# A change to a kernel

A Trainium2 kernel in Tile for eight cores. Each change is traced through the code before it is run; then its result is given, and at the end why.

## The inputs

From the reference program:

~~~python
kernel_name = 'mk_adj_ffn_d1_adj_r2_de0d4d'
~~~

The reference program's inputs, by name, type and shape, before any split over the cores:

~~~text
x: bfloat16 [4096, 128]
adj: bfloat16 [4096, 4096]
L0_gnn_neigh_W: bfloat16 [128, 128]
L0_gnn_lin_W: bfloat16 [128, 256]
L0_ffn_ln1_w: bfloat16 [128]
L0_ffn_ln2_w: bfloat16 [128]
L0_ffn_wq: bfloat16 [128, 128]
L0_ffn_wk: bfloat16 [64, 128]
L0_ffn_wv: bfloat16 [64, 128]
L0_ffn_wo: bfloat16 [128, 128]
L0_ffn_router_w: bfloat16 [8, 128]
L0_ffn_w1: bfloat16 [8, 341, 128]
L0_ffn_w2: bfloat16 [8, 128, 341]
L0_ffn_w3: bfloat16 [8, 341, 128]
~~~

## The kernel

This version passes the check below. Parts that the changes do not touch are left out, as marked.

~~~python
import numpy as np
from contextlib import ExitStack
import concourse.bass as bass
import concourse.tile as tile
from concourse import mybir
from concourse.masks import make_identity
BF = mybir.dt.bfloat16
F32 = mybir.dt.float32
FR = mybir.dt.float32r
I32 = mybir.dt.int32
ACTF = mybir.ActivationFunctionType
OP = mybir.AluOpType
AX = mybir.AxisListType
N = 4096
C = 128
NT = 512
HD = 32
NE = 8
HID = 341
GROUPS = [list(range(8))]
SUB = [(0, 114), (114, 114), (228, 113)]
def input_shard_spec():
    return {}
def _tables():
# ... lines 25 to 29 left out
    for r in range(8):
        cs[r, :, 0, :] = np.tile(cos[r::8].T, (4, 1))
        cs[r, :, 1, :] = np.tile(sin[r::8].T, (4, 1))
# ... lines 33 to 40 left out
def kernel(tc, ins, outs):
# ... lines 42 to 48 left out
    def rsqrt(pool, v, n, tag):
        y = pool.tile([128, n], F32, tag=tag + "y", name=tag + "y")
        nc.gpsimd.tensor_tensor(y[:], v, mhalf[0][:, 0:n], op=OP.pow)
        return y
    mhalf = []
    with ExitStack() as es:
        cp = es.enter_context(tc.sbuf_pool(name="const", bufs=1))
        wk_ = es.enter_context(tc.sbuf_pool(name="work", bufs=2))
        ident = cp.tile([128, 128], BF, name="ident")
        ident32 = cp.tile([128, 128], F32, name="ident32")
        fold = cp.tile([128, 64], BF, name="fold")
        maskf = cp.tile([128, 19], F32, name="maskf")
        ln1 = cp.tile([128, 1], BF, name="ln1")
        ln2 = cp.tile([128, 1], BF, name="ln2")
        ln1f = cp.tile([128, 1], F32, name="ln1f")
        ln2f = cp.tile([128, 1], F32, name="ln2f")
        W1T = cp.tile([128, NE * HID + 1], BF, name="W1T")
        W3T = cp.tile([128, NE * HID + 1], BF, name="W3T")
        W2T = cp.tile([114, 24, C], BF, name="W2T")
        adjw = cp.tile([128, 512], BF, name="adjw")
        WoA = cp.tile([64, 4, 130], F32, name="WoA")
        RwT = cp.tile([128, 8], F32, name="RwT")
        Qst = cp.tile([97, 4, 2, 304], FR, name="Qst")
        snd = [cp.tile([128, 384], FR, name=f"snd{i}") for i in range(2)]
        x1 = cp.tile([128, 4, C], F32, name="x1")
        xnr = cp.tile([128, 4, C], F32, name="xnr")
        KG = [cp.tile([128, 8, 384], FR, name="KG")] * 2
# ... lines 76 to 78 left out
        nw = gpe.tile([128, C], BF, name="nw")
        lw = gpe.tile([128, 2 * C], BF, name="lw")
        wq = gpe.tile([128, C], BF, name="wq")
        wkv = gpe.tile([128, C], BF, name="wkv")
        wo = gpe.tile([128, C], BF, name="wo")
        rw = gpe.tile([8, C], BF, name="rw")
        xo = gpe.tile([128, 4, C], BF, name="xo")
        WqT = gpe.tile([128, 2, C], FR, name="WqT")
        WkT = gpe.tile([128, 2, C], FR, name="WkT")
        WvT = gpe.tile([128, C], FR, name="WvT")
        L1T = gpe.tile([128, C], F32, name="L1T")
        L2T = gpe.tile([128, C], F32, name="L2T")
        nwc = gpe.tile([128, C], F32, name="nwc")
        MM = gpe.tile([128, 129], F32, name="MM")
        cs = gpe.tile([128, 2, NT], F32, name="cs")
        w1n = gpe.tile([128, 22, C], BF, name="w1n")
        w3n = gpe.tile([128, 22, C], BF, name="w3n")
        w2n = gpe.tile([128, NE, HID + 1], BF, name="w2n")
        xzf = gpe.tile([128, 4, C], F32, name="xzf")
        fo = gpe.tile([128, 4, C], F32, name="fo")
        foS = gpe.tile([128, 4, C], FR, name="foS")
        foT = gpe.tile([128, 4, C], F32, name="foT")
        fA = gae.tile([128, 32, C], FR, name="fA")
        adj_t = [gae.tile([128, N], BF, name=f"adj{b}") for b in range(4)]
# ... lines 103 to 105 left out
        mhalf.append(cp.tile([128, 4], F32, name="mhalf"))
# ... lines 107 to 109 left out
        def load_adj(b):
            for hf in range(2):
                nc.sync.dma_start(
                    out=adj_t[b][:, 2048 * hf:2048 * hf + 2048],
                    in_=adjv[bass.ds(pid, 1), b, :, 2048 * hf:2048 * hf + 2048].rearrange("o p j -> (o p) j"))
# ... lines 115 to 123 left out
        gate = gpe.tile([1, 4], F32, name="gate")
        nwl = gpe.tile([128, 1], F32, name="nwl")
# ... lines 126 to 129 left out
        chk = cp.tile([128, 20], F32, name="chk")
        ones1 = cp.tile([128, 1], F32, name="ones1")
        flag = cp.tile([1, 1], I32, name="flag")
# ... lines 133 to 141 left out
        st = gpe.tile([128, 4, 6], F32, name="st")
# ... lines 143 to 145 left out
        dm = gpe.tile([128, 4], F32, name="dm")
        mean = gpe.tile([128, 4], F32, name="mean")
        var = gpe.tile([128, 4], F32, name="var")
# ... lines 149 to 155 left out
        rs = gpe.tile([128, 4], F32, name="rs")
        rh = gpe.tile([128, 4], F32, name="rh")
        rt = gpe.tile([128, 4], F32, name="rt")
        nc.vector.tensor_scalar(rh[:], var[:], -0.5, None, op0=OP.mult)
        nc.vector.tensor_scalar(rs[:].bitcast(I32), var[:].bitcast(I32), -0.5, float(0x5F3759DF), op0=OP.mult, op1=OP.add)
        for _ in range(2):
# ... lines 162 to 191 left out
        bankf = [lambda: ppe.tile([128, 512], F32, tag="mi", name="mi", bufs=3),
                 lambda: ppe.tile([128, 1024], BF, tag="tr", name="tr", bufs=3)]
        def bank():
            return bankf[0]()
        def trbank():
            return bankf[1]()
        ats = {}
        nev = [0]
        def T(P, g, i):
            if i == 0:
                ats[P, g] = gae.tile([128, 8, 2, 128], FR, tag="at", name="at", bufs=5)
# ... lines 203 to 208 left out
            src = pt[:].rearrange("p (a b) -> p a b", a=8)
            if P == 0 and nev[0] % 2 == 1:
                nc.vector.tensor_copy(at[:, :, i, :], src)
            else:
# ... lines 213 to 215 left out
        def M(P, g):
            if g == 0:
                pAs[P] = ppe.tile([128, 512], F32, tag="A", name="pA", bufs=2)
            at = ats.pop((P, g))
            for m in range(8):
                k = 8 * g + m
                nc.tensor.matmul(pAs[P][:, 0:256], lhsT=fA[:, k, :], rhs=at[:, m].rearrange("p i t -> p (i t)"),
                                 start=(k == 0), stop=(k == 31))
        def smalls1():
            p = trbank()
            nc.tensor.transpose(p[:, 0:128], lw[:, 0:128], ident[:])
            nc.tensor.transpose(p[:, 128:256], lw[:, 128:256], ident[:])
            nc.scalar.copy(L1T[:], p[:, 0:128])
            nc.scalar.copy(L2T[:], p[:, 128:256])
            pm = bank()
            nc.tensor.matmul(pm[:, 0:128], lhsT=nwc[:], rhs=L2T[:], start=True, stop=True)
            nc.scalar.copy(MM[:, 0:128], pm[:, 0:128])
        def smalls2():
# ... lines 234 to 249 left out
        def smalls3():
            p = trbank()
            nc.tensor.transpose(p[:, 0:128], wo[:], ident[:])
            nc.tensor.transpose(p[0:128, 128:136], rw[:], ident[0:8, 0:8])
            for h in range(4):
                nc.scalar.copy(WoA[0:32, h, 0:128], p[32 * h:32 * h + 32, 0:128])
            nc.scalar.copy(RwT[:], p[:, 128:136])
        def ownf1():
            p = bank()
            for b in range(4):
                nc.tensor.transpose(p[:, 128 * b:128 * b + 128], fo[:, b, :], ident32[:])
            nc.scalar.copy(foT[:].rearrange("p b c -> p (b c)"), p[:])
        def ownf2():
            pz = bank()
            for b in range(4):
                nc.tensor.matmul(pz[:, 128 * b:128 * b + 128], lhsT=foT[:, b, :], rhs=L1T[:], start=True, stop=True)
            nc.vector.tensor_tensor(xzf[:].rearrange("p b c -> p (b c)"), xo[:].rearrange("p b c -> p (b c)"), pz[:], op=OP.add)
        ATs = {}
        def evac_A(P):
            ATs[P] = wk_.tile([128, 2, 128], F32, tag="AT", name="AT")
            nc.vector.tensor_copy(ATs[P][:].rearrange("p i t -> p (i t)"), pAs.pop(P)[:, 0:256])
        xnf = {}
        def chain(P, qfirst):
            bs = (2 * P, 2 * P + 1)
            AT = ATs[P]
            pz = bank()
            pzv = pz[:].rearrange("p (i w) -> p i w", i=2)
            for i in range(2):
                nc.tensor.matmul(pzv[:, i, 0:129], lhsT=AT[:, i, :], rhs=MM[:], start=True, stop=True)
            rd = wk_.tile([128, 2], F32, tag="rd", name="rd")
            nc.vector.tensor_scalar(rd[:], pzv[:, :, 128], 1.0, None, op0=OP.add)
            nc.vector.reciprocal(rd[:], rd[:])
            s6 = wk_.tile([128, 2, 6], F32, tag="s6", name="s6")
            mv = wk_.tile([128, 2, 2], F32, tag="mv", name="mv")
            va = wk_.tile([128, 2, 2], F32, tag="va", name="va")
# ... lines 285 to 291 left out
            nc.vector.tensor_scalar(va[:, 1, :], mv[:, :, 1], 1.0 + 1e-6, 1e-11, op0=OP.mult, op1=OP.add)
            yield
            r2 = rsqrt(wk_, va[:].rearrange("p a b -> p (a b)"), 4, "rb")
            ops = []
            hb = wk_.tile([128, 2, C], F32, tag="hb", name="hb")
# ... lines 297 to 302 left out
            else:
                for f in ops:
                    f()
                    yield
            def xn():
                for i, b in enumerate(bs):
                    nc.gpsimd.tensor_scalar(xnr[:, b, :], x1[:, b, :], mv[:, i, 0:1], r2[:, i:i + 1], op0=OP.subtract, op1=OP.mult)
            xnf[P] = xn
            yield
            p = bank()
            for i in range(2):
                nc.tensor.transpose(p[:, 128 * i:128 * i + 128], hb[:, i, :], ident32[:])
            hT = wk_.tile([128, 2, 256], FR, tag="hT", name="hT")
# ... lines 316 to 318 left out
            def proj(dst, w):
                for l in range(2):
                    nc.tensor.matmul(dst, lhsT=w, rhs=hT[:, l, :], start=(l == 0), stop=(l == 1))
            yield
            tb = slice(256 * P, 256 * P + 256)
            def kpart():
# ... lines 325 to 332 left out
                t1 = wk_.tile([128, 256], F32, tag="t1", name="t1", bufs=1)
                t2 = wk_.tile([128, 256], F32, tag="t2", name="t2", bufs=1)
# ... lines 335 to 343 left out
            def qpart():
# ... lines 345 to 348 left out
                q1 = wk_.tile([128, 256], F32, tag="q1", name="q1", bufs=1)
                q2 = wk_.tile([128, 256], F32, tag="q2", name="q2", bufs=1)
                qh = wk_.tile([128, 256], FR, tag="qh", name="qh", bufs=1)
                yield
                nc.vector.tensor_tensor(q1[:], pqv[:, 0, :], cs[:, 0, tb], op=OP.mult)
                yield
                nc.vector.tensor_tensor(q2[:], pqv[:, 1, :], cs[:, 1, tb], op=OP.mult)
                yield
                nc.vector.tensor_tensor(q1[:], q1[:], q2[:], op=OP.add)
                yield
                nc.vector.tensor_copy(qh[:], q1[:])
                for h in range(4):
# ... lines 361 to 364 left out
                    else:
                        for k in range(2):
                            nc.sync.dma_start(out=Qst[32 * k:32 * k + 32, h, P, 0:256].bitcast(F32), in_=qh[hs, :].bitcast(F32))
                yield
                for h in range(4):
                    hs = slice(32 * h, 32 * h + 32)
                    nc.vector.tensor_tensor(Qst[64:96, h, P, 0:256], q1[hs, :], qh[hs, :].bitcast(F32), op=OP.subtract)
                    yield
            for f in ((qpart, kpart) if qfirst else (kpart, qpart)):
                r = f()
                if r is not None:
                    yield from r
                else:
                    yield
        wprep = []
        wcopy = [nc.scalar.copy]
        for (t, TT) in ((w1n, W1T), (w3n, W3T)):
            for g in range(3):
                def f(t=t, TT=TT, g=g):
                    nk = min(8, 22 - 8 * g)
                    pw = trbank()
                    for m in range(nk):
                        nc.tensor.transpose(pw[:, 124 * m:124 * m + 124], t[0:124, 8 * g + m, :], ident[0:124, 0:124])
                    dst = TT[:, 0:NE * HID].rearrange("c (p k) -> c k p", k=22)[:, 8 * g:8 * g + nk, :]
                    wcopy[0](dst, pw[:, 0:124 * nk].rearrange("c (k p) -> c k p", p=124))
                wprep.append(f)
        for g in range(3):
            def f(g=g):
                pw = trbank()
                for m in range(8):
                    u = 8 * g + m
                    e, j = divmod(u, 3)
                    o, n = SUB[j]
                    nc.tensor.transpose(pw[0:114, 128 * m:128 * m + 128], w2n[:, e, o:o + 114], ident[:])
                wcopy[0](W2T[:, 8 * g:8 * g + 8, :].rearrange("p a b -> p (a b)"), pw[0:114, :])
            wprep.append(f)
        def gather(i):
            with tc.collective(replica_groups=GROUPS, shared_outs=[KG[i][:]], sems=1) as cc:
                (recv,) = cc.sems
                inc = cc.remote_dma_broadcast_einops(KG[i][:], snd[i][:], remote_sem=recv,
                                                     repeat="R p f -> S p R f")
                cc.wait_inc(recv, inc, acquire=[KG[i][:]])
        man = tc.manual_schedule(engines={mybir.EngineType.PE})
        man.__enter__()
        for g in range(4):
            T(0, g, 0)
        smalls1()
        for g in range(4):
            T(0, g, 1)
        ownf1()
        smalls2()
        M(0, 0)
        M(0, 1)
        M(0, 2)
        T(1, 0, 0)
        M(0, 3)
        evac_A(0)
        ownf2()
        T(1, 1, 0)
        ch = chain(0, False)
        next(ch)
        next(ch)
        T(1, 2, 0)
        T(1, 3, 0)
        T(1, 0, 1)
        T(1, 1, 1)
        M(1, 0)
        next(ch)
        T(1, 2, 1)
        next(ch)
        M(1, 1)
        T(1, 3, 1)
        gather(0)
        next(ch)
        xnf[0]()
        smalls3()
        M(1, 2)
        M(1, 3)
        man.__exit__(None, None, None)
        man = tc.manual_schedule(engines={mybir.EngineType.PE, mybir.EngineType.DVE, mybir.EngineType.Activation,
                                          mybir.EngineType.Pool})
        man.__enter__()
        for _ in range(4):
            next(ch)
        evac_A(1)
        next(ch)
        next(ch)
        pp.__exit__(None, None, None)
        ga.__exit__(None, None, None)
        ap_ = es.enter_context(tc.sbuf_pool(name="att", bufs=1, side="right", reuse_waits="tile"))
        Vst = ap_.tile([128, 32, 2, 64], FR, name="Vst")
        KV = ap_.tile([97, 2, 32, 128], FR, name="KV")
        VR = ap_.tile([128, 16, 128], BF, name="VR")
        nc.gpsimd.memset(Vst[:, :, :, 32:64].bitcast(F32), 1.0)
        def relayout(i, c0, c1, e0, e1):
            for g in range(2):
                kvcopy(i, g, c0, c1, e0, e1)
        def kvcopy(i, g, c0, c1, e0, e1):
            src = KG[i][:, :, 0:256].rearrange("p r (c i) -> p c r i", i=16)
            kd = KV[:, g, 16 * i:16 * i + 16, :].rearrange("p c (r i) -> p c r i", i=16)
            e0(kd[0:64, c0:c1], src[64 * g:64 * g + 64, c0:c1])
            e1(kd[64:96, c0:c1], src[64 * g:64 * g + 32, c0:c1])
        def vlayout(i, eng):
            vs = KG[i][:, :, 256:384].bitcast(BF).rearrange("p r (c i) -> p c r i", i=16)
            vd = VR[:].rearrange("p c (r i) -> p c r i", i=16)
            eng(vd, vs)
        al = es.enter_context(tc.sbuf_pool(name="attL", bufs=1, reuse_waits="tile"))
        every = [[al.tile([128, 8, C], BF, name=f"every{i}{b}") for b in range(2)] for i in range(2)]
        scale = float(1.0 / np.sqrt(np.float32(HD)))
        acc = [al.tile([128, 2, C], F32, name=f"acc{i}") for i in range(2)]
        acp = [al.tile([128, 2, C], F32, name=f"acp{i}") for i in range(2)]
        flatT = [al.tile([128, 256], BF, name=f"flatT{i}") for i in range(2)]
        wgt = [al.tile([128, 2, 8], F32, name=f"wgt{i}") for i in range(2)]
        olT = [al.tile([64, 4, 256], F32, name=f"olT{i}") for i in range(2)]
        msks = [al.tile([128, 2, 8], F32, name=f"msk{i}") for i in range(2)]
        ths = [al.tile([128, 2, 8], F32, name=f"th{i}") for i in range(2)]
        lgs = [al.tile([128, 2, 8], F32, name=f"lg{i}") for i in range(2)]
        x2s = [al.tile([128, 2, C], F32, name=f"x2{i}") for i in range(2)]
        def post_z(hf, b, alloc):
            x2 = x2s[hf]
            rl = chk[:, 8 * hf:8 * hf + 8].rearrange("p (b h) -> p b h", b=2)
            zs = []
            for g in range(2):
                z = alloc[0]()
                zv = z[:].rearrange("p (i w) -> p i w", i=2)
                zs.append(zv)
                for i in range(2):
                    h = 2 * g + i
                    nc.tensor.matmul(zv[:, i, 0:129], lhsT=olT[hf][:, h, 128 * b:128 * b + 128], rhs=WoA[:, h, 0:129],
                                     start=True, stop=True)
            for g in range(2):
                nc.vector.reciprocal(rl[:, b, 2 * g:2 * g + 2], zs[g][:, :, 128])
            for h in range(4):
                nc.vector.scalar_tensor_tensor(x2[:, b, :], zs[h // 2][:, h % 2, 0:128], rl[:, b, h:h + 1],
                                               xnr[:, 2 * hf + b, :] if h == 0 else x2[:, b, :], op0=OP.mult, op1=OP.add)
            yield
        def post(hf, alloc, tanh):
            bs = slice(2 * hf, 2 * hf + 2)
            x2 = x2s[hf]
            if not tanh:
                nc.gpsimd.tensor_tensor(acc[hf][:], x1[:, bs, :], x2[:], op=OP.add)
            sq = wk_.tile([128, 2, C], F32, tag="sq", name="sq", bufs=1)
            ssq = chk[:, 16 + 2 * hf:18 + 2 * hf]
            if tanh:
                for b in range(2):
                    nc.scalar.activation(sq[:, b, :], x2[:, b, :], ACTF.Square, accum_out=ssq[:, b:b + 1])
                yield
                nc.gpsimd.tensor_scalar(ssq, ssq, 1.0 / 128, 1e-6, op0=OP.mult, op1=OP.add)
                rr = rsqrt(wk_, ssq, 2, "rc")
                nc.gpsimd.tensor_tensor(acc[hf][:], x1[:, bs, :], x2[:], op=OP.add)
                yield
            else:
                for b in range(2):
                    nc.vector.scalar_tensor_tensor(sq[:, b, :], x2[:, b, :], 1.0, x2[:, b, :], op0=OP.mult, op1=OP.mult,
                                                   accum_out=ssq[:, b:b + 1])
                nc.vector.tensor_scalar(ssq, ssq, 1.0 / 128, 1e-6, op0=OP.mult, op1=OP.add)
                rr = rsqrt(wk_, ssq, 2, "rc")
            fl = wk_.tile([128, 2, C], F32, tag="fl", name="fl", bufs=1)
            for b in range(2):
                nc.vector.tensor_scalar(fl[:, b, :], x2[:, b, :], rr[:, b:b + 1], None, op0=OP.mult)
            done = checks.pop()() if checks and tanh else None
            for _ in range(1 if tanh else 4):
                yield
            pf = alloc[0]()
            for b in range(2):
                nc.tensor.transpose(pf[:, 128 * b:128 * b + 128], fl[:, b, :], ident32[:])
            fT = wk_.tile([128, 256], F32, tag="fT", name="fT", bufs=1)
            nc.vector.tensor_scalar(fT[:], pf[:, 0:256], ln2f[:, 0:1], None, op0=OP.mult)
            (nc.gpsimd if tanh else nc.vector).tensor_copy(flatT[hf][:], fT[:])
            if done:
                done()
            yield
            pl = alloc[0]()
            plv = pl[:, 0:16].rearrange("p (b e) -> p b e", b=2)
            for b in range(2):
                nc.tensor.matmul(plv[:, b, :], lhsT=fT[:, 128 * b:128 * b + 128], rhs=RwT[:], start=True, stop=True)
            mx = wk_.tile([128, 2], F32, tag="mx", name="mx")
            lg = lgs[hf]
            t8 = wk_.tile([128, 2, 8], F32, tag="t8", name="t8")
            bc = lambda t: t.unsqueeze(2).to_broadcast([128, 2, 8])
            nc.vector.tensor_reduce(mx[:], plv, axis=AX.X, op=OP.max)
            if tanh:
                yield
            nc.vector.tensor_tensor(lg[:], plv, bc(mx[:]), op=OP.subtract)
            th = ths[hf]
            nc.scalar.activation(th[:], lg[:], ACTF.Tanh if tanh else ACTF.Exp, scale=0.5 if tanh else 1.0)
            yield "logits"
            msk = msks[hf]
            nu = wk_.tile([128, 2, 8], F32, tag="nu", name="nu")
            zs = wk_.tile([128, 2], F32, tag="zs", name="zs")
            den = wk_.tile([128, 2], F32, tag="den", name="den")
            t8s = [lambda b=b: nc.vector.max(t8[:, b, :], lg[:, b, :]) for b in range(2)]
            mks = [lambda: nc.vector.tensor_tensor(msk[:], lg[:], t8[:, :, 1:2].to_broadcast([128, 2, 8]), op=OP.is_ge)]
            to_exp = [
                lambda: nc.vector.tensor_scalar(nu[:], th[:], -1.0, 1.0, op0=OP.mult, op1=OP.add),
                lambda: nc.vector.reciprocal(nu[:], nu[:]),
                lambda: nc.vector.scalar_tensor_tensor(th[:], th[:], 1.0, nu[:], op0=OP.add, op1=OP.mult),
            ]
            ops = [f for p in zip(to_exp, t8s + mks) for f in p] if tanh else t8s + mks
            ops += [
                lambda: nc.vector.tensor_reduce(zs[:], th[:], axis=AX.X, op=OP.add),
                lambda: nc.vector.tensor_tensor(th[:], th[:], msk[:], op=OP.mult),
                lambda: nc.vector.tensor_reduce(den[:], th[:], axis=AX.X, op=OP.add),
                lambda: nc.vector.scalar_tensor_tensor(den[:], zs[:], 1e-9, den[:], op0=OP.mult, op1=OP.add),
                lambda: nc.vector.reciprocal(den[:], den[:]),
                lambda: nc.vector.tensor_tensor(wgt[hf][:], th[:], bc(den[:]), op=OP.mult),
            ]
            for f in ops:
                f()
                if tanh:
                    yield
            yield
        posts = []
        checks = []
        alloc = [None]
        def step_posts():
            if posts:
                if next(posts[0], 1) == 1:
                    posts.pop(0)
        with tc.psum_pool(name="psS", bufs=2, reuse_waits="tile") as pp:
            O = [[None, None], [None, None]]
            Ov = [[None, None], [None, None]]
            def open_O(q):
                for g in range(2):
                    O[g][q] = pp.tile([128, 512], F32, tag=f"O{g}{q}", name=f"O{g}{q}", bufs=1)
                    Ov[g][q] = O[g][q][0:64, :].rearrange("p (h t) -> p h t", h=2)
            def mbank(tags):
                n_ = [0]
                def f(dt=F32):
                    n_[0] ^= 1
                    return pp.tile([128, 512 if dt == F32 else 1024], dt, tag=tags[n_[0]], name="xb", bufs=1)
                return f
            early, late = mbank(("O01", "O11")), mbank(("O00", "O10"))
            alloc[0] = late
            bankf[:] = [early, lambda: early(BF)]
            def keep_warm(n):
                S = pp.tile([128, 2, 512], F32, tag="S", name="Sw")
                for k in range(n):
                    nc.tensor.matmul(S[:, k % 2, :], lhsT=ident[:], rhs=adjw[:], start=True, stop=True)
            def vprep(i, eng):
                for hf in range(2):
                    pv = late()
                    pv8 = pv[:].rearrange("p (c w) -> p c w", c=8)
                    for c in range(8):
                        nc.tensor.matmul(pv8[:, c, :], lhsT=VR[:, 8 * hf + c, :], rhs=fold[:], start=True, stop=True)
                    c0 = 16 * i + 8 * hf
                    eng(Vst[:, c0:c0 + 8, :, 0:32], pv8.rearrange("p c (g d) -> p c g d", g=2))
            def diag(hf):
                b = 16 * hf
                cm = [(b + c, 2) for c in range(0, 8, 2)] + [(b + c, 4) for c in range(8, 16, 4)]
                return [(hf, c, m, g) for (c, m) in cm for g in range(2)]
# ... lines 616 to 620 left out
            def span(hf, c):
                lo = max(0, c - 16 * hf) * 16
                return lo, 256 - lo
            def emit_S(it):
                hf, c0, m, g = it
                S = pp.tile([128, 2, 512], F32, tag="S", name="S")
                Sv = S[:].rearrange("p a w -> p (a w)").rearrange("p (d h w) -> p d h w", d=m, h=2)
                for d in range(m):
                    lo, _ = span(hf, c0 + d)
                    n = span(hf, c0)[1]
                    nc.tensor.matmul(Sv[:, d, :, 0:n], lhsT=KV[0:96, g, c0 + d, :], rhs=Qst[0:96, 2 * g:2 * g + 2, hf, lo:lo + n],
                                     start=True, stop=True)
                return Sv
            def emit_exp(it, Sv):
                hf, c0, m, g = it
                n = span(hf, c0)[1]
                P = al.tile([128, 1024], FR, tag="P", name="P", bufs=4)
# ... lines 638 to 646 left out
            def mask_P(Pv, m):
                Pd = Pv[:, :, :, 0:16].rearrange("p d h w -> p (d h) w")
                nc.vector.scalar_tensor_tensor(Pd, Pd.bitcast(F32), 1e30, maskf[:, 0:16].unsqueeze(1).to_broadcast([128, 2 * m, 16]),
                                               op0=OP.min, op1=OP.mult)
            def emit_PV(it, Pv):
                hf, c0, m, g = it
                for d in range(m):
                    c = c0 + d
                    lo, n = span(hf, c)
                    nc.tensor.matmul(Ov[g][hf][:, :, lo:256], lhsT=Vst[:, c, g, :], rhs=Pv[:, d, :, 0:n],
                                     start=(c == 0), stop=(c == 16 * hf + 15), skip_group_check=True)
            def evac_ol(q, j0, j1, act=False):
                for g in range(2):
                    (nc.scalar.copy if act and g else nc.vector.tensor_copy)(olT[q][:, 2 * g:2 * g + 2, j0:j1], Ov[g][q][:, :, j0:j1])
            cv, ca, cg = nc.vector.tensor_copy, nc.scalar.copy, nc.gpsimd.tensor_copy
            bankf[:] = [late, lambda: late(BF)]
            bankf[:] = [early, lambda: early(BF)]
            ch1 = chain(1, True)
            next(ch1)
            bankf[:] = [late, lambda: late(BF)]
            wprep.pop(0)()
            wprep.pop(0)()
            keep_warm(5)
            next(ch)
            kvcopy(0, 0, 0, 4, ca, ca)
            kvcopy(0, 1, 0, 4, cv, cg)
            vlayout(0, cv)
            next(ch)
            bankf[1] = lambda: pp.tile([128, 2, 512], F32, tag="S", name="Sx")[:].rearrange("p a w -> p (a w)").bitcast(BF)
            wprep.pop(0)()
            bankf[:] = [early, lambda: early(BF)]
            S_ = {0: emit_S(items[0])}
            for _ in range(3):
                next(ch1)
            vprep(0, cv)
            S_[1] = emit_S(items[1])
            next(ch1)
            kvcopy(0, 0, 4, 8, cv, cg)
            kvcopy(0, 1, 4, 8, cv, cg)
            kvcopy(0, 0, 8, 16, cv, cg)
            kvcopy(0, 1, 8, 16, cv, cg)
            open_O(0)
            prevP = None
            for i, it in enumerate(items):
                if i == nA:
                    for _ in ch1:
                        pass
                    gather(1)
                    xnf[1]()
                    wcopy[0] = nc.vector.tensor_copy
                    man.__exit__(None, None, None)
                    open_O(1)
                    bankf[:] = [late, lambda: late(BF)]
                Pv = emit_exp(it, S_.pop(i))
                if i in sch:
                    for _ in range(sch[i]):
                        next(ch1)
                if i in (7, 8, 9):
                    wcopy[0] = nc.vector.tensor_copy
                    wprep.pop(0)()
                if i == nA + 6:
                    relayout(1, 0, 16, nc.vector.tensor_copy, nc.gpsimd.tensor_copy)
                    vlayout(1, nc.vector.tensor_copy)
                if i == nA + 9:
                    vprep(1, nc.vector.tensor_copy)
                if i + 2 < len(items):
                    S_[i + 2] = emit_S(items[i + 2])
                if i > 0:
                    emit_PV(items[i - 1], prevP)
                prevP = Pv
                if i == nA:
                    evac_ol(0, 0, 256)
                    posts += [post_z(0, 0, alloc), post_z(0, 1, alloc), post(0, alloc, False)]
                elif i > 0 and items[i - 1] == (1, 22, 2, 1):
                    evac_ol(1, 0, 128)
                elif i > nA + 6 and i % 2 == 0 and wprep:
                    wprep.pop(0)()
                else:
                    step_posts()
            while wprep:
                wprep.pop(0)()
            while posts:
                step_posts()
            man = tc.manual_schedule(engines={mybir.EngineType.PE, mybir.EngineType.DVE, mybir.EngineType.Activation,
                                              mybir.EngineType.Pool})
            man.__enter__()
            warm = al.tile([114, 512], BF, tag="sa", name="warm", bufs=3)
            nc.scalar.activation(warm[0:1, 0:1], prevP[0:1, 0, 0, 0:1].bitcast(F32), ACTF.Silu)
            emit_PV(items[-1], prevP)
            evac_ol(1, 128, 256, True)
            for _ in post_z(1, 0, alloc):
                pass
        res = cp.tile([128, 4, C], BF, name="res")
        ov = out.rearrange("(b p r) c -> p b r c", b=4, p=128, r=8)
        with tc.psum_pool(name="psM", bufs=6, reuse_waits="tile") as pp:
            def ab():
                return pp.tile([128, 512], F32, tag="ab", name="ab")
            alloc[0] = ab
            ybs = {}
            def W2(hf, u, hh, k):
                e, j = divmod(u, 3)
                n = SUB[j][1]
                if j == 0:
                    ybs[e] = pp.tile([128, 512], F32, tag="y", name="yb", bufs=2)
                yb = ybs[e]
                for b in range(2):
                    nc.tensor.matmul(yb[:, 128 * b:128 * b + 128], lhsT=hh[0:n, k, 128 * b:128 * b + 128],
                                     rhs=W2T[0:n, u, :], start=(j == 0 and b == 0), stop=(j == 2),
                                     skip_group_check=True)
                if j == 2:
                    if e == NE - 1:
                        for b in range(2):
                            nc.vector.scalar_tensor_tensor(res[:, 2 * hf + b, :], yb[:, 128 * b:128 * b + 128], wgt[hf][:, b, e:e + 1],
                                                           acc[hf][:, b, :], op0=OP.mult, op1=OP.add)
                    elif e in on_dve[hf]:
                        for b in range(2):
                            nc.vector.scalar_tensor_tensor(acc[hf][:, b, :], yb[:, 128 * b:128 * b + 128], wgt[hf][:, b, e:e + 1],
                                                           acc[hf][:, b, :], op0=OP.mult, op1=OP.add)
                        if e == 5:
                            nc.gpsimd.tensor_tensor(acc[hf][:], acc[hf][:], acp[hf][:], op=OP.add)
                    else:
                        ysc = acp[hf] if e == 0 else al.tile([128, 2, C], F32, tag="ysc", name="ysc", bufs=3)
                        def scale_y(b):
                            nc.scalar.activation(ysc[:, b, :], yb[:, 128 * b:128 * b + 128], ACTF.Identity, scale=wgt[hf][:, b, e:e + 1])
                            if e > 0 and b == 1:
                                nc.gpsimd.tensor_tensor(acp[hf][:], acp[hf][:], ysc[:], op=OP.add)
                        later.extend([lambda: scale_y(0), lambda: scale_y(1)])
                        if e == 4:
                            while later:
                                later.pop(0)()
            on_dve = ((5, 6), (5, 6))
            later = []
            def moe(hf):
                pend = []
                def w2_pair(p):
                    W2(hf, p[0], p[1], 0)
                    W2(hf, p[0] + 1, p[1], 1)
                for pr_ in range(12):
                    if hf == 0 and pr_ == 5:
                        next(p1[0])
                    last = pr_ == 11
                    pa, pb = ab(), ab()
                    pav = pa[0:114].rearrange("p (k t) -> p k t", k=2)
                    pbv = pb[0:114].rearrange("p (k t) -> p k t", k=2)
                    order = [(0, k) for k in range(2)] + [(1, k) for k in range(2)]
                    if last:
                        order = [(i, k) for k in range(2) for i in range(2)]
                    for (i, k) in order:
                        e, j = divmod(2 * pr_ + k, 3)
                        ho = e * HID + SUB[j][0]
                        nc.tensor.matmul((pav, pbv)[i][:, k, :], lhsT=(W1T, W3T)[i][:, ho:ho + 114], rhs=flatT[hf][:],
                                         start=True, stop=True)
                    sa = al.tile([114, 512], BF, tag="sa", name="sa", bufs=3)
                    hh = al.tile([114, 2, 256], BF, tag="hh", name="hh", bufs=4)
                    pieces = [slice(0, 256), slice(256, 512)] if last else [slice(0, 512)]
                    hv = hh[:].rearrange("p k t -> p (k t)")
                    for sl in pieces:
                        nc.scalar.activation(sa[:, sl], pa[0:114, sl], ACTF.Silu)
                    for _ in range(len(later)):
                        later.pop(0)()
                    if hf == 0 and pr_ == 3:
                        p1.append(post(1, alloc, True))
                        next(p1[0])
                    if hf == 0 and pr_ == 7:
                        next(p1[0])
                    if hf == 0 and last:
                        assert next(p1[0]) == "logits"
                    if len(pend) >= 2:
                        w2_pair(pend.pop(0))
                    if hf == 1:
                        for _ in range((9, 1, 1, 1, 1)[min(pr_, 4)]):
                            next(p1[0], None)
                    for sl in pieces:
                        nc.vector.tensor_tensor(hv[:, sl], sa[:, sl], pb[0:114, sl], op=OP.mult)
                    if hf == 0 and pr_ == 1:
                        for _ in post_z(1, 1, alloc):
                            pass
                    if hf == 0 and pr_ == 3:
                        next(p1[0])
                    if hf == 0 and pr_ == 10:
                        bads.append(nc.values_load(flag[0:1, 0:1], min_val=0, max_val=2560))
                    if hf == 0 and pr_ == 9:
                        next(p1[0])
                    pend.append((2 * pr_, hh))
                for p in pend:
                    w2_pair(p)
            def check_flag():
                g1 = wk_.tile([128, 20], F32, tag="g1", name="g1")
                ct = wk_.tile([128, 1], F32, tag="ct", name="ct")
                nc.vector.tensor_scalar(g1[:], chk[:], 2e-30, None, op0=OP.is_ge)
                nc.vector.scalar_tensor_tensor(g1[:], chk[:], 1e30, g1[:], op0=OP.is_le, op1=OP.mult, accum_out=ct[:])
                def total():
                    pc = ab()
                    nc.tensor.matmul(pc[0:1, 0:1], lhsT=ct[:], rhs=ones1[:], start=True, stop=True)
                    nc.vector.tensor_copy(flag[:], pc[0:1, 0:1])
                return total
            def true_max_rows():
                ki = al.tile([128, 1024], I32, tag="P", name="ki", bufs=4)
                kneg = [al.tile([128, 1024], F32, tag="P", name="kneg", bufs=4)]
                thr = wk_.tile([128, 4], F32, tag="thr", name="thr")
                nc.gpsimd.memset(KV[96:97].bitcast(F32), 1.0)
                nc.gpsimd.iota(ki[:], pattern=[[128, 8], [1, 8], [8, 16]], base=0, channel_multiplier=0)
                nc.vector.tensor_copy(kneg[0][:], ki[:])
                nc.vector.tensor_scalar(kneg[0][:], kneg[0][:], -0.5, -1e30, op0=OP.add, op1=OP.mult)
                nc.vector.tensor_scalar(thr[:, 0:1], maskf[:, 18:19], 1e30, None, op0=OP.mult)
                with tc.For_i(0, 4, 1) as h:
                    for b in range(4):
                        ng = 2 * b + 2
                        qs = slice(128 * (b % 2), 128 * (b % 2) + 128)
                        mxg = wk_.tile([128, 8], F32, tag="mxg", name="mxg")
                        qc = WkT[0:96, 1, :]
                        nc.gpsimd.tensor_copy(qc, Qst[0:96, bass.ds(h, 1), b // 2, qs].rearrange("p o t -> p (o t)"))
                        for q in range(ng):
                            S = ab()
                            nc.tensor.matmul(S[:], lhsT=qc,
                                             rhs=KV[0:96, bass.ds(h // 2, 1), 4 * q:4 * q + 4, :].rearrange("p o c k -> p (o c k)"),
                                             start=True, stop=True)
                            if q >= 2 * b:
                                o = 512 * (q - 2 * b)
                                Sm = al.tile([128, 1024], F32, tag="P", name="Sm", bufs=4)
                                nc.vector.scalar_tensor_tensor(Sm[:, 0:512], kneg[0][:, o:o + 512], thr[:, 0:1], S[:],
                                                               op0=OP.add, op1=OP.min)
                                nc.vector.tensor_reduce(mxg[:, q:q + 1], Sm[:, 0:512], axis=AX.X, op=OP.max)
                            else:
                                nc.vector.tensor_reduce(mxg[:, q:q + 1], S[:], axis=AX.X, op=OP.max)
                        mxr = wk_.tile([128, 1], F32, tag="mxr", name="mxr")
                        nc.vector.tensor_reduce(mxr[:], mxg[:, 0:ng], axis=AX.X, op=OP.max)
                        pr = ab()
                        nc.tensor.matmul(pr[0:1, 0:128], lhsT=mxr[:], rhs=ident32[:], start=True, stop=True)
                        nc.vector.tensor_scalar(Qst[96:97, bass.ds(h, 1), b // 2, qs].rearrange("p o t -> p (o t)"),
                                                pr[0:1, 0:128], -1.0, None, op0=OP.mult)
            def safe_attention():
                wi = al.tile([128, 1024], I32, tag="P", name="wi", bufs=4)
                W = al.tile([128, 1024], F32, tag="P", name="W", bufs=4)
                nc.gpsimd.iota(wi[:], pattern=[[8, 1024]], base=-4096, channel_multiplier=0)
                nc.vector.tensor_copy(W[:], wi[:])
                nc.vector.tensor_scalar(W[:], W[:], maskf[:, 17:18], None, op0=OP.is_ge)
                z64 = WkT[:, 0, 0:64]
                nc.gpsimd.memset(z64.bitcast(F32), 0.0)
                Oa = [[ab() for _ in range(2)] for _ in range(2)]
                for g in range(2):
                    for hf in range(2):
                        Ov[g][hf] = Oa[g][hf][0:64, :].rearrange("p (h t) -> p h t", h=2)
                def flush(first):
                    for g in range(2):
                        for hf in range(2):
                            nc.tensor.matmul(Oa[g][hf][0:64, :], lhsT=z64[0:96, :], rhs=KV[0:96, 0, 0:4, :].rearrange("p c k -> p (c k)"),
                                             start=first, stop=not first, skip_group_check=True)
                flush(True)
                with tc.For_i(0, 32, 1) as c:
                    kc = WqT[0:97]
                    vc = WvT[:].rearrange("p (g d) -> p g d", g=2)
                    nc.gpsimd.tensor_copy(kc.unsqueeze(2), KV[:, :, bass.ds(c, 1), :])
                    nc.gpsimd.tensor_copy(vc.unsqueeze(1), Vst[:, bass.ds(c, 1), :, :])
                    for hf in range(2):
                        for g in range(2):
                            P = al.tile([128, 1024], FR, tag="P", name="P2", bufs=4)
                            Pv = P[:, 0:512].rearrange("p (h w) -> p h w", h=2)
                            S = pp.tile([128, 512], F32, tag="y", name="S2", bufs=2)
                            Sv = S[:].rearrange("p (h w) -> p h w", h=2)
                            nc.tensor.matmul(Sv[:], lhsT=kc[:, g, :], rhs=Qst[:, 2 * g:2 * g + 2, hf, 0:256], start=True, stop=True)
                            nc.scalar.activation(P[:, 0:512], S[:], ACTF.Exp, scale=scale)
                            nc.vector.scalar_tensor_tensor(
                                Pv, Pv.bitcast(F32), 1e30,
                                W[:, bass.ds(512 + 256 * hf - 16 * c, 256)].unsqueeze(1).to_broadcast([128, 2, 256]),
                                op0=OP.min, op1=OP.mult)
                            nc.tensor.matmul(Ov[g][hf][:], lhsT=vc[:, g, :], rhs=Pv, start=False, stop=False, skip_group_check=True)
                flush(False)
                for hf in range(2):
                    evac_ol(hf, 0, 256)
            def safe_z():
                for hf in range(2):
                    nc.gpsimd.tensor_copy(x2s[hf][:], xnr[:, 2 * hf:2 * hf + 2, :])
                with tc.For_i(0, 4, 1) as h:
                    for hf in range(2):
                        oc = wk_.tile([128, 256], F32, tag="fT", name="oc", bufs=1)
# ... lines 923 to 925 left out
                        for b in range(2):
                            nc.tensor.matmul(zv[:, b, 0:129], lhsT=oc[0:64, 128 * b:128 * b + 128],
                                             rhs=WoA[:, bass.ds(h, 1), 0:129].rearrange("p o w -> p (o w)"), start=True, stop=True)
                        rl = wk_.tile([128, 2], F32, tag="mx", name="rl")
                        nc.vector.reciprocal(rl[:], zv[:, :, 128])
# ... lines 931 to 933 left out
            def safe_moe():
                with tc.For_i(0, NE, 1) as e:
                    y = pp.tile([128, 512], F32, tag="y", name="ys", bufs=2)
                    for j in range(3):
                        n = SUB[j][1]
                        pab = [ab(), ab()]
                        for (dst, WT) in zip(pab, (W1T, W3T)):
                            nc.tensor.matmul(dst[0:n, 0:256], lhsT=WT[:, bass.ds(e * HID + SUB[j][0], n)], rhs=flatT[0][:],
                                             start=True, stop=True)
                        sa = al.tile([114, 512], BF, tag="sa", name="sa", bufs=3)
                        nc.scalar.activation(sa[0:n, 0:256], pab[0][0:n, 0:256], ACTF.Silu)
                        hh = al.tile([114, 2, 256], BF, tag="hh", name="hh", bufs=4)
                        nc.vector.tensor_tensor(hh[0:n, 0, :], sa[0:n, 0:256], pab[1][0:n, 0:256], op=OP.mult)
                        for b in range(2):
                            nc.tensor.matmul(y[:, 128 * b:128 * b + 128], lhsT=hh[0:n, 0, 128 * b:128 * b + 128],
                                             rhs=W2T[0:n, bass.ds(3 * e + j, 1), :].rearrange("p o c -> p (o c)"),
                                             start=(j == 0 and b == 0), stop=(j == 2), skip_group_check=True)
                    for b in range(2):
                        nc.vector.scalar_tensor_tensor(acc[0][:, b, :], y[:, 128 * b:128 * b + 128],
# ... lines 953 to 955 left out
            for hf in range(2):
                moe(hf)
                if hf == 0:
                    wb = ab()
                    for _ in range(2):
                        nc.tensor.matmul(wb[:], lhsT=ident[:], rhs=adjw[:], start=True, stop=True)
                man.__exit__(None, None, None)
                if hf == 0:
                    assert not checks
                    with tc.If(bads[0] < 2560, preferred_fallthrough_block=False):
                        true_max_rows()
                        safe_attention()
                        safe_z()
                        posts += [post(0, alloc, False)]
                        while posts:
                            step_posts()
                        for what in post(1, alloc, True):
                            if what == "logits":
                                break
                        safe_moe()
                        nc.vector.tensor_copy(res[:, 0:2, :], acc[0][:])
                        warm = al.tile([114, 512], BF, tag="sa", name="warm", bufs=3)
# ... lines 978 to 990 left out
~~~

## The check

Each version is built for the chip and then run in the instruction-level simulator with its race detector on. The run must end, and the outputs must be finite and agree with the reference within bounds. A version can fail by a data race, a semaphore race, a deadlock, NaN or inf, wrong values, a read of memory that it has not written, or a refusal by the build. The simulator fills memory that was never written with NaN and refuses most reads of bytes that still belong to an earlier tile. Tile gives a tile its slot at its first write; tiles of one tag take their slots in the order in which the code first writes them, while other ready work may be reordered; a deadlock over slots is found when the kernel is built. The race detector takes semaphore waits and drains, with what follows from them, as order. Queue order serves between TensorE's matmuls and transposes, except in the row-tile case below; on another engine it does not order a compute instruction's write after an earlier compute instruction's read, whatever the distance. It also counts as data races, when nothing orders them, two engines on one PSUM bank and 32-partition quadrant, reads included; two matmuls from different row tiles of one tiling mode into one bank and quadrant; and two Pool instructions in which different Q7 cores both read or both write the same 16 partitions, the cores being counted from each operand's start partition. A wait on an engine's compute instruction covers its earlier compute instructions. Most reads of SBUF or PSUM bytes last written under another tensor's name are refused, padding included.

## Change 1, to the kernel above

~~~diff
--- before.py
+++ after.py
@@ -480,7 +480,7 @@
         ths = [al.tile([128, 2, 8], F32, name=f"th{i}") for i in range(2)]
         lgs = [al.tile([128, 2, 8], F32, name=f"lg{i}") for i in range(2)]
         x2s = [al.tile([128, 2, C], F32, name=f"x2{i}") for i in range(2)]
-        def post_z(hf, b, alloc):
+        def post_z(hf, b, alloc, fine=False):
             x2 = x2s[hf]
             rl = chk[:, 8 * hf:8 * hf + 8].rearrange("p (b h) -> p b h", b=2)
             zs = []
@@ -497,6 +497,8 @@
             for h in range(4):
                 nc.vector.scalar_tensor_tensor(x2[:, b, :], zs[h // 2][:, h % 2, 0:128], rl[:, b, h:h + 1],
                                                xnr[:, 2 * hf + b, :] if h == 0 else x2[:, b, :], op0=OP.mult, op1=OP.add)
+                if fine and h < 3:
+                    yield
             yield
         def post(hf, alloc, tanh):
             bs = slice(2 * hf, 2 * hf + 2)
@@ -734,8 +736,9 @@
             nc.scalar.activation(warm[0:1, 0:1], prevP[0:1, 0, 0, 0:1].bitcast(F32), ACTF.Silu)
             emit_PV(items[-1], prevP)
             evac_ol(1, 128, 256, True)
-            for _ in post_z(1, 0, alloc):
-                pass
+            z10 = post_z(1, 0, alloc, True)
+            for _ in range(3):
+                next(z10)
         res = cp.tile([128, 4, C], BF, name="res")
         ov = out.rearrange("(b p r) c -> p b r c", b=4, p=128, r=8)
         with tc.psum_pool(name="psM", bufs=6, reuse_waits="tile") as pp:
@@ -774,7 +777,7 @@
                         if e == 4:
                             while later:
                                 later.pop(0)()
-            on_dve = ((5, 6), (5, 6))
+            on_dve = ((5, 6), (2, 5, 6))
             later = []
             def moe(hf):
                 pend = []
@@ -818,9 +821,15 @@
                             next(p1[0], None)
                     for sl in pieces:
                         nc.vector.tensor_tensor(hv[:, sl], sa[:, sl], pb[0:114, sl], op=OP.mult)
+                    if hf == 0 and pr_ == 0:
+                        next(z10)
                     if hf == 0 and pr_ == 1:
-                        for _ in post_z(1, 1, alloc):
-                            pass
+                        z11 = post_z(1, 1, alloc, True)
+                        next(z11)
+                        next(z11)
+                    if hf == 0 and pr_ == 2:
+                        next(z11)
+                        next(z11)
                     if hf == 0 and pr_ == 3:
                         next(p1[0])
                     if hf == 0 and pr_ == 10:
~~~

### Trace

1. The hunks, in order.
 - Hunk 1: `post_z` gains `fine=False`. No buffer changes.
 - Hunk 2: with `fine`, there is a yield after h = 0, 1 and 2. The x2 accumulation that reads `zs[0]` and `zs[1]` can be cut into four.
 - Hunk 3: `z10` gets three `next` calls inside the `psS` block instead of running to its end. Its fourth part is left over.
 - Hunk 4: `on_dve` for hf = 1 gains e = 2. This touches `acc[1]`, `acp[1]`, tag `y`, tag `ysc` and `wgt[1]`.
 - Hunk 5: `next(z10)` at pr_ 0, two `next(z11)` at pr_ 1 and two at pr_ 2. This touches `x2s[1]`, tag `ab`, and the bank held by `zs[1]` of z10.

2. The generator is counted by hand. The first `next` runs both g loops of matmuls, both reciprocals and h = 0. The second runs h = 1 and the third h = 2. The fourth runs h = 3 and stops at the closing `yield`. So z10 leaves h = 3, and z11 with 2 + 2 calls completes. No `next` meets StopIteration.

3. Are the names defined? `z10` is set in the kernel's scope and read by `moe` as a closure. `z11` is set at pr_ 1 and read at pr_ 2 of the same call of `moe`. Both uses carry `hf == 0`. Names close.

4. Who reads `x2s[1]` too early? Its first consumer is `p1.append(post(1, alloc, True))` followed by `next(p1[0])` at pr_ 3, where Square reads both b. Block 0 is finished at pr_ 0 and block 1 at pr_ 2, both emitted earlier, so the tracked dependency holds. The reciprocals into `chk` still occur in each generator's first part, ahead of any check on them. That closes.

5. Does hunk 4 use `wgt[1]` before it is made? After "logits", the tanh branch has 6 zipped operations and 6 more, each with a yield; `wgt` is the 12th. For hf = 1, pr_ 0 makes 9 steps and pr_ 1, 2 and 3 one each, so it is written at pr_ 3. Expert 2 ends at u = 8, which is pair 4. `if len(pend) >= 2` pops pair 0 at pr_ 2, so pair 4 pops at pr_ 6. That is after `wgt` and after `acc[1]`, which was formed during hf = 0.

6. Is a term lost or doubled? For hf = 1, e = 0 fills `acp`; 1, 3 and 4 go through `ysc`; 2, 5 and 6 go to `acc`; e = 5 adds `acp`; 7 forms `res`. Each occurs once. At e = 4 `later` is emptied before e = 5. The DVE reads one PSUM operand, `yb`, with SBUF operands beside it, which is legal. The `y` slots: e = 2 opens at pair 3 (pr_ 5), after e = 0 was scaled at pr_ 4; e = 4 opens at pair 6 (pr_ 8), after e = 2 was read at pr_ 6. Hunk 4 is sound.

7. Does z11 hold `ab` slots too long? There are six. In code order pr_ 0 takes 0 and 1, pr_ 1 takes 2 and 3, z11 takes 4 and 5, and pr_ 2 and pr_ 3 can reuse the four slots of pr_ 0 and pr_ 1. z11's last reads are emitted at pr_ 2, ahead of the pr_ 4 matmuls. The pr_ 2 product reads the `pb` of pr_ 2, not z11's banks. No cycle there.

8. What does z10's fourth part read? `zs[h // 2]` with h = 3 is `zs[1]`, from `alloc[0]`, which was `late` when the two matmul groups were issued. That tile belongs to `psS`. The part is emitted after `with tc.psum_pool(name="psS", ...)` has ended and `psM` has opened. `psM` has 6 one-bank `ab` slots and 2 `y` slots, all 8 banks, so some slot covers the bank of `zs[1]`. Nothing printed moves that tile out.

9. Which tag is it? `late` toggles `n_`; an odd call gives `O10`, an even one `O00`. The visible calls are: two `wprep` early on, two in `vprep(0, cv)`, four in the two `post_z(0, b)`, two in `vprep(1, ...)`, two in `post(0)`, and three for the remaining `wprep`. Of the nine `wprep`, one goes to S and three at i = 7, 8, 9 go through `early`. That is 15. z10 then makes calls 16 and 17: `zs[0]` in `O00`, `zs[1]` in `O10`. `sch`, `items` and parts of `chain` are left out; the count assumes that they add no `late` call and that nA exceeds 9.

10. Where would `O10` lie? The first tile of `psS` is `pz` of `ch1` through `early`, whose first call is `O11`. The next is the first `wprep` through `late`, `O10`. Both writes are PE instructions under the open manual schedule. If banks go to tags in that order, `O11` is bank 0 and `O10` bank 1, with `ab` slots 0 and 1 on them.

11. What happens at pr_ 0? `pa, pb = ab(), ab()` are first written by the four W1/W3 matmuls, `pa` before `pb`. On that layout `pb` takes bank 1 and must wait until `zs[1]` is released, which needs its last reader, the h = 3 instruction. On the DVE the code emits `nc.vector.tensor_tensor(hv[:, sl], sa[:, sl], pb[0:114, sl], op=OP.mult)` first and `next(z10)` after it. The manual schedule opened before `warm` names PE, DVE, Activation and Pool, and its exit comes only after `moe(hf)`, so the DVE order is fixed.

12. Is there an escape? The product needs `pb`; `pb` needs the release; the release needs h = 3; h = 3 stands behind the product. On another layout, with `O10` under slots 2 to 5 or under `y`, the read is emitted before those slots' first writes at pr_ 1 or pr_ 2, and the cycle vanishes. Were the release not to count the late read, the matmul would overwrite bytes still to be read. The old code ran h = 3 inside `psS`, so it had none of this.

13. Weighing. Hunk 4 and z11 hold up. The one serious place is h = 3 of z10, read from a closed pool's bank after the new pool's first two tiles are written. The printed order points to a slot cycle between PE and DVE that the build would find. Bank placement, and the treatment of a tile read after its pool closes, are not printed, so a pass stays possible. The forecast is a deadlock.

Verdict before the run: it deadlocks (chance of passing: 36 in 100).

### Result

The version deadlocked.

~~~text
concourse.bass_interp.DeadlockException: Deadlock detected!
Core 0, ins I-1294, BassTilePoolBoundary (release boundary of pool psS) from kernel.py::586 deadlocked waiting for instruction I-1309, InstTensorScalarPtr from kernel.py::498 to complete in instruction I-1294
Core 0, ins I-1294, BassTilePoolBoundary (release boundary of pool psS) from kernel.py::586 deadlocked waiting for instruction I-2397, BassTileRelease from test.py::544 to start in instruction I-1294
Core 0, ins I-1296, BassTilePoolBoundary (alloc boundary of pool psM) from kernel.py::744 deadlocked waiting for instruction I-1294, BassTilePoolBoundary (release boundary of pool psS) from kernel.py::586 to start in instruction I-1296
Core 0, ins I-1301, InstMatmult from kernel.py::800 deadlocked waiting for instruction I-1296, BassTilePoolBoundary (alloc boundary of pool psM) from kernel.py::744 to complete in instruction I-1301
Core 0, ins I-1302, InstMatmult from kernel.py::800 deadlocked waiting for instruction I-1296, BassTilePoolBoundary (alloc boundary of pool psM) from kernel.py::744 to complete in instruction I-1302
Core 0, ins I-1302, InstMatmult from kernel.py::800 deadlocked waiting for instruction I-1301, InstMatmult from kernel.py::800 to start in instruction I-1302
Core 0, ins I-1303, InstMatmult from kernel.py::800 deadlocked waiting for instruction I-1301, InstMatmult from kernel.py::800 to start in instruction I-1303
Core 0, ins I-1303, InstMatmult from kernel.py::800 deadlocked waiting for instructio
~~~

## Trying a fix

Step 11 found this cycle. I-1309 (line 498, h = 3 of `z10`) holds boundary I-1294 of `psS`, which holds I-1296 of `psM` and matmuls I-1301 to I-1303 at line 800, on whatever banks. The cut message omits the product. The fourth part must run before `psS` closes.

~~~diff
--- before.py
+++ after.py
@@ -738,5 +738,5 @@
             evac_ol(1, 128, 256, True)
             z10 = post_z(1, 0, alloc, True)
-            for _ in range(3):
+            for _ in range(4):
                 next(z10)
         res = cp.tile([128, 4, C], BF, name="res")
@@ -822,6 +822,4 @@
                     for sl in pieces:
                         nc.vector.tensor_tensor(hv[:, sl], sa[:, sl], pb[0:114, sl], op=OP.mult)
-                    if hf == 0 and pr_ == 0:
-                        next(z10)
                     if hf == 0 and pr_ == 1:
                         z11 = post_z(1, 1, alloc, True)
~~~

Four calls of `next(z10)` issue every read of its two `psS` banks before the pool ends, so no DVE instruction behind the first product holds the boundary. The split `z11` and expert 2 on the DVE stay. `z11` allocates and finishes inside `psM`, its `ab` slots are not needed again before pr_ 4, and the `y` count is unchanged. What remains is a second fault that the deadlock hid, which the printed order does not suggest. Chance of passing: 92 in 100.

The patched version passed the check.

The run confirms that the deadlock is gone; the patched version was not run on a chip. The patch cures the fault and gives up only the delay of h = 3 of `z10`; splitting `z11` and moving expert 2 stay, neither tested alone. "The fourth part must run before `psS` closes" is too strong: `next(z10)` placed before the pr_ 0 product would give the same DVE order. That place was not run.

## Why change 1 failed

The rule that decides the case comes from the message: where the new pool lies on the old pool's banks, its alloc boundary waits for the old pool's release boundary, and that one waits for the last reader of the old pool's tiles, also where the read is emitted after the `with` block. Here that reader, h = 3 of `z10`, stands on the DVE behind the pr_0 product, and the product needs the matmuls that wait for the new pool's boundary. This last leg is read from the code, as the message is cut before it. Before the change, `for _ in post_z(1, 0, alloc)` ran to its end inside the block, so every such read stood ahead of the first product in the DVE order.

On a chip. The build stops while the instructions are being ordered, so no program exists and nothing reaches a chip.

The trace in hindsight. The forecast was right. Step 8, with its `psS` tile read after the pool's end, and the fixed DVE order that steps 11 and 12 name decided it.

Step 11 is wrong about where the wait falls, at "`pb` takes bank 1 and must wait until `zs[1]` is released": the message stops the first matmul, which writes `pa`, at the pool boundary.

Step 12 is false at "On another layout, [...] the cycle vanishes": the boundary stands ahead of the first matmul whichever bank `zs[1]` has. So the call count of step 9 and the layout of step 10 were not needed; step 9 also rested on left-out lines and step 10 on a guess. The doubt in step 13 about a read after the pool closes is settled: the boundary waits for it.

The z11 split and hunk 4 stay in the patched version.

To carry over. When a generator that reads PSUM tiles is split across a pool's end, count its `next` calls and find where the last read of the old pool's tiles is emitted. Before the `with` block ends is the plain safe place; where the new pool lies on the old pool's banks and the queue is manually ordered, a later read needs a place in that queue ahead of everything that depends on the new pool's tiles. Where the new pool lies on the old pool's banks, a read left over behind a new-pool consumer in a manually ordered queue closes a cycle through the pool boundary.
